# A change to a kernel

A Trainium2 kernel in raw Bass. Each change is traced through the code before it is run; then its result is given, and at the end why.

## The inputs

From the reference program:

~~~python
kernel_name = 'mk_pixart_resid_d1_seqx_r4_b9a11b'
~~~

The reference program's inputs, by name, type and shape:

~~~text
x: float32 [16, 256, 256]
ctx_1024: float32 [16, 120, 256]
condB_pt: float32 [16]
_lenS2: int32 [16]
L0_xcond_W_a: float32 [256, 256]
L0_xcond_W_c: float32 [256, 512]
L0_ffn_w12: float32 [8, 1024, 256]
L0_ffn_w3: float32 [8, 256, 512]
L0_ffn_gate_w: float32 [8, 256]
~~~

## The kernel

This version passes the check below. Parts that the changes do not touch are left out, as marked.

~~~python
import concourse.bass as bass
from concourse import mybir
from contextlib import ExitStack
F32 = mybir.dt.float32
F32R = mybir.dt.float32r
BF16 = mybir.dt.bfloat16
I32 = mybir.dt.int32
ACT = mybir.ActivationFunctionType
ALU = mybir.AluOpType
AX = mybir.AxisListType
ds = bass.ds
P = 128
NB = 16
QT = 2
D = 256
DC = D // P
L = 120
NE = 8
FH = 512
FC = FH // P
TOK = NB * QT * P
WINDOW, DEV_POW, MASKED, EPS = 16.0, 128.0, 1.0e9, 1.0e-5
META = D
IDCOL = META + NE
ROW = 272
CAP = TOK + P
XS_ROWS = NE * CAP + P
NBLK = 2 * TOK // P + NE - 1
TABW = 3
RT = 2 * QT
WE = DC * 2 * FH + FC * D
PC = 1024
EARLY = 6
LATE = NE - EARLY
WCH = 2 * PC
CHUNKS = EARLY * WE // WCH
LATEP = LATE * WE // PC
POOLP = 2
WALL = 2 * NE * WE
LATE0 = 2 * EARLY * WE
W2OFF = 2 * DC * 2 * FH
BIG = 3.0e38
CREDIT = 4
U = 4
PEEL = 8
def done(n):
    return CREDIT + 1 + n
def freed(n, ring):
    return CREDIT + 1 + n - ring
def landed(n, u):
    return (n - u) * (16 // U) + 16
def settle(engine, sem):
    engine.sem_inc(sem, 1)
def link(engine, instruction, sem, value):
    instruction.then_inc(sem, 1)
    engine.wait_ge(sem, value)
def build(nc, x_d, ctx_d, cond_d, len_d, wa_d, wc_d, w_d, gate_d, out_d):
    xs = nc.dram_tensor("expert_rows", [XS_ROWS, ROW], F32, kind="Internal").ap()
    x_v = x_d.rearrange("(b j p) d -> p b j d", j=QT, p=P)
    out_v = out_d[0:TOK, :].rearrange("(b j p) d -> p b j d", j=QT, p=P)
    with ExitStack() as ctx:
        def sem(name):
            return ctx.enter_context(nc.semaphore(name))
        def place(stack):
            return lambda name, shape, dt=F32: stack.enter_context(nc.sbuf_tensor(name, shape, dt))
        sb = place(ctx)
        ident = sb("ident", [P, P])
# ... lines 68 to 73 left out
            wall = sb("wall", [P, WALL], F32R)
# ... lines 75 to 94 left out
            vg = sb("vg", [L, 2, D])
            tS = sb("tS", [P, QT, L])
            ex = sb("ex", [P, QT, L])
            en = sb("en", [P, QT, L])
            eT = sb("eT", [L, QT, P])
# ... lines 100 to 107 left out
            keep = sb("keep", [P, L])
            bias = sb("bias", [P, L])
# ... lines 110 to 113 left out
            wst = sb("wst", [P, WCH])
# ... lines 115 to 119 left out
            h2T = sb("h2T", [P, QT, DC, P])
            xrow = sb("xrow", [P, U * QT, ROW])
            gw = sb("gw", [P, DC, NE])
# ... lines 123 to 128 left out
            tmin = sb("tmin", [P, QT])
            rsum = sb("rsum", [P, QT])
            rinv = sb("rinv", [P, QT])
# ... lines 132 to 134 left out
            rstd = sb("rstd", [P, U, 4])
            nmr = sb("nmr", [P, 2, 4])
            mhalf = sb("mhalf", [P, 4])
            sc = sb("sc", [P, RT, NE])
            m12 = sb("m12", [P, 2, RT])
            k12 = sb("k12", [P, 2, RT])
            dm = sb("dm", [P, RT])
# ... lines 142 to 144 left out
            rt = sb("rt", [P, RT, NE])
            rk = sb("rk", [P, RT, NE])
            oh = sb("oh", [P, 2, RT, NE])
# ... lines 148 to 165 left out
        def bank(name, shape, stack):
            return stack.enter_context(nc.psum_tensor(name, shape, F32))
# ... lines 168 to 182 left out
        score = psR[:, 0:RT * NE].rearrange("p (j e) -> p j e", e=NE)
# ... lines 184 to 189 left out
        s_w = sem("s_w")
# ... lines 191 to 208 left out
        s_h = sem("s_h")
        s_hTp = sem("s_hTp")
        s_hT = sem("s_hT")
        s_k = sem("s_k")
        s_v = sem("s_v")
        s_ms = sem("s_ms")
# ... lines 215 to 217 left out
        s_t = sem("s_t")
        s_ex = sem("s_ex")
        s_ri = sem("s_ri")
        s_en = sem("s_en")
        s_eTp = sem("s_eTp")
        s_eT = sem("s_eT")
        s_o = sem("s_o")
        s_th = sem("s_th")
        s_x2 = sem("s_x2")
        s_nmr = sem("s_nmr")
        s_h2 = sem("s_h2")
        s_h2Tp = sem("s_h2Tp")
        s_h2T = sem("s_h2T")
        s_g = sem("s_g")
        s_sc = sem("s_sc")
        s_dm = sem("s_dm")
        s_e2 = sem("s_e2")
# ... lines 235 to 239 left out
        s_r = sem("s_r")
        s_q = sem("s_q")
        s_whi = sem("s_whi")
        s_wlo = sem("s_wlo")
# ... lines 244 to 263 left out
        R_OPS, Q_OPS = 11, 6
        block = ctx.enter_context(nc.Block())
        def start(engine, *sems):
            for s in sems:
                engine.sem_inc(s, CREDIT)
        STEPS1 = NB + 6
        def here(n):
            return not isinstance(n, int) or 0 <= n < NB
        def pair(s, u):
            return u % 2 == 1 and here(s - 5)
        def numbered(s, u):
            return u % 2 == 0 and here(s - 6)
        def chunk(s, u):
            if not isinstance(s, int):
                return s // 2 if u % 2 == 0 else None
            return CHUNKS - 1 if s == NB + 2 else s // 2 if s % 2 == 0 and s < NB else None
        def phase1(engine, step):
            for s in range(PEEL):
                step(s, s % U)
            with engine.Fori(PEEL, NB - U + 1, U) as g:
                for u in range(U):
                    step(g + u, u)
            for s in range(NB, STEPS1):
                step(s, s % U)
        STEPS2 = NBLK + 2
        def exists(n):
            return not isinstance(n, int) or 0 <= n < NBLK
        def phase2(engine, step, peel):
            end = peel + (NBLK - peel) // U * U
            for i in range(peel):
                step(i, i % U)
            with engine.Fori(peel, end - U + 1, U) as g:
                for u in range(U):
                    step(g + u, (peel + u) % U)
            for i in range(end, STEPS2):
                step(i, i % U)
        def entry(b, column):
            return tab[0:1, ds(b, 1), column:column + 1].rearrange("a b c -> a (b c)")
        @block.sync
        def _(sp):
            sp.dma_start(cond[:, :], cond_d.rearrange("(a n) -> a n", a=1).to_broadcast([P, NB])).then_inc(s_pos, 16)
            sp.dma_start(leni[:, :], len_d.rearrange("(a n) -> a n", a=1).to_broadcast([P, NB])).then_inc(s_pos, 16)
            def load(b, u):
                if not isinstance(b, int) or b >= U:
                    sp.wait_ge(s_res[u], 4 * (b - u))
                    sp.wait_ge(s_h2, freed(b, U))
                    sp.wait_ge(s_v, freed(b, U))
                sp.dma_start(xt[:, u, :, :], x_v[:, ds(b, 1), :, :].rearrange("p b j d -> p (b j) d")).then_inc(s_x[u], 16)
                sp.dma_start(cx[:, u, :, :], ctx_d[:, ds(b, 1), :, :].rearrange("p b c l -> p (b c) l")).then_inc(s_cx[u], 16)
            def load_chunk(n):
                if not isinstance(n, int) or n > 0:
                    sp.wait_ge(s_wlo, freed(n, 1))
                sp.dma_start(wst[:, :], w_d[:, ds(n * WCH, WCH)]).then_inc(s_w, 16)
            def store(b, u):
                sp.wait_ge(s_x2, done(b))
                sp.dma_start(out_v[:, ds(b, 1), :, :].rearrange("p b j d -> p (b j) d"), xt[:, u, :, :]).then_inc(s_res[u], 16)
            load(0, 0)
            sp.dma_start(wa[:, :, :], wa_d).then_inc(s_mat, 16)
            sp.dma_start(wc[:, :, :], wc_d).then_inc(s_mat, 16)
            load_chunk(0)
            sp.dma_start(gw[:, :, :], gate_d).then_inc(s_mat, 16)
            for b in range(1, U):
                load(b, b)
# ... lines 327 to 335 left out
            for b in range(NB - U, NB):
                store(b, b % U)
            def load_late(q):
                sp.dma_start(late_raw[:, q, :], w_d[:, EARLY * WE + q * PC:EARLY * WE + (q + 1) * PC]).then_inc(s_late[q], 16)
            for q in range(LATEP - 2):
                load_late(q)
            sp.wait_ge(s_wlo, done(CHUNKS - 1))
            load_late(LATEP - 2)
            sp.wait_ge(s_h2, done(NB - 1))
            for u in range(U):
                sp.wait_ge(s_res[u], 16 * (NB // U))
            load_late(LATEP - 1)
            sp.dma_start(xs[NE * CAP:NE * CAP + P, :], tail[:, :]).then_inc(s_fill, 16)
            sp.dma_start(out_d[TOK:TOK + P, :], tail[:, 0:D]).then_inc(s_fill, 16)
            sp.wait_ge(s_tailrow, 1)
            for e in range(NE):
                r = sp.value_load(tailrow[0:1, e:e + 1], min_val=e * CAP, max_val=e * CAP + TOK)
                sp.dma_start(xs[ds(r, P), :], tail[:, :]).then_inc(s_fill, 16)
            sp.wait_ge(s_tab, 1)
            sp.wait_ge(s_scat, 64 * NB)
            sp.wait_ge(s_fill, 16 * (NE + 2))
            def load_block(b, u):
                r = sp.value_load(entry(b, 0), min_val=0, max_val=NE * CAP)
                sp.wait_ge(s_xtp, freed(b, U))
                sp.wait_ge(s_meta, freed(b, U))
                sp.dma_start(xb[:, u, :], xs[ds(r, P), :]).then_inc(s_xb[u], 16)
            for b in range(U):
                load_block(b, b)
# ... lines 364 to 370 left out
        def _(pool):
            start(pool, s_x2, s_rstd, s_rows)
            n = 0
            def made(instruction):
                nonlocal n
                n += 1
                link(pool, instruction, s_iota, n)
            exact = dict(allow_small_or_imprecise_dtypes=True)
            pool.iota(lidx[:, :], pattern=[[1, L]], base=0, channel_multiplier=0, **exact)
            pool.memset(mhalf[:, :], -0.5)
            pool.memset(ident[:, :], 0.0).then_inc(s_cst, 1)
            pool.iota(pcol[:, :], pattern=[[0, 1]], base=0, channel_multiplier=1, **exact).then_inc(s_cst, 1)
            pool.wait_ge(s_cst, 1)
# ... lines 384 to 400 left out
            def step(s, u):
                o, uo = s - 2, (u - 2) % U
                h_ = s - 3
                c, uc = s - 6, (u - 6) % U
                def scatter(k, j):
                    tile = uc % 2 * QT + j
                    pool.indirect_dma_start(
                        xs, bass.IndirectOffsetOnAxis(ap=idx[:, uc // 2, k, tile:tile + 1], axis=0),
                        xrow[:, uc * QT + j, :], None).then_inc(s_scat, 16)
                if isinstance(s, int) and s == STEPS1 - 2:
                    for q in range(POOLP):
                        pool.wait_ge(s_late_hi, q + 1)
                        pool.tensor_tensor(late[:, q, 1, :], late_raw[:, q, :], late[:, q, 0, :].bitcast(F32),
                                           ALU.subtract).then_inc(s_pool_lo, 1)
                lo, hi = (0 if here(s) else 2), (4 if here(h_) else 2)
                if lo < hi:
                    pool.wait_ge(s_ve, done(s))
                    pool.tensor_tensor(rstd[:, u, lo:hi], ve[:, lo:hi], mhalf[:, lo:hi], ALU.pow).then_inc(s_rstd, 1)
                if isinstance(s, int) and s == 0:
                    rest()
                if here(c):
                    if not isinstance(c, int) or 0 < c <= NB - U:
                        pool.wait_ge(s_scat, 64 * c)
                    if not isinstance(c, int) or c <= NB - U:
                        pool.sem_inc(s_rows, 1)
                    pool.wait_ge(s_idx, done(c))
                    settle(pool, s_settle_pool)
                    scatter(0, 0)
                    scatter(1, 0)
                if here(o):
                    pool.wait_ge(s_th, done(o))
                    pool.tensor_tensor(xt[:, uo, :, :], xt[:, uo, :, :], th[:, :, :], ALU.add).then_inc(s_x2, 1)
                if here(c):
                    scatter(0, 1)
                    scatter(1, 1)
            phase1(pool, step)
            def step2(i, u):
                k, uk = i - 2, (u - 2) % U
                if exists(k):
                    pool.wait_ge(s_yb, done(k))
                    if not isinstance(k, int) or k > 0:
                        pool.wait_ge(s_add, 16 * k)
                    settle(pool, s_settle_pool)
                    pool.indirect_dma_start(out_d, bass.IndirectOffsetOnAxis(ap=meta[:, uk, NE:NE + 1].bitcast(I32), axis=0),
                                            yb[:, uk % 2, :], None, compute_op=ALU.add).then_inc(s_add, 16)
            pool.wait_ge(s_fill, 16 * (NE + 2))
            for u in range(U):
# ... lines 448 to 450 left out
        def _(act):
            start(act, s_h, s_vg, s_eT, s_hT, s_h2T, s_e2, s_whi, s_th, s_ex, s_h2, s_xhi, s_hhi, s_sil, s_yb)
            act.wait_ge(s_gdev, 2)
            act.activation(gauss[:, :], gdev[:, :], ACT.Exp, scale=-1.0 / DEV_POW).then_inc(s_gauss, 1)
            act.wait_ge(s_gauss, 1)
            def late_hi(pieces):
                for q in pieces:
                    act.wait_ge(s_late[q], 16)
                    act.activation(late[:, q, 0, :], late_raw[:, q, :], ACT.Copy).then_inc(s_late_hi, 1)
            def step(s, u):
                a, ua = s - 1, (u - 1) % U
                o, uo = s - 2, (u - 2) % U
                h_, uh = s - 3, (u - 3) % U
                if isinstance(s, int) and s == NB + 3:
                    late_hi(range(LATEP // 2))
                if here(a):
                    act.wait_ge(s_hTp, done(a))
                    act.wait_ge(s_o, freed(a, 2))
                    act.activation(hT[:, ua % 2, :, :, :], psHT[:, :, :, :], ACT.Copy).then_inc(s_hT, 1)
                if here(o):
                    act.wait_ge(s_eTp, done(o))
                    act.wait_ge(s_o, freed(o, 1))
                    act.activation(eT[:, :, :], psSE[0:L, 2:4, :], ACT.Copy).then_inc(s_eT, 1)
                n = chunk(s, u)
                if n is not None:
                    act.wait_ge(s_w, 16 * n + 16)
                    act.activation(wall[:, ds(n * 2 * WCH, 2 * WCH)].rearrange("p (q h c) -> p q h c", h=2, c=PC)[:, :, 0, :],
                                   wst[:, :].rearrange("p (q c) -> p q c", c=PC), ACT.Copy).then_inc(s_whi, 1)
                if here(a):
                    act.wait_ge(s_t, done(a))
                    act.wait_ge(s_en, freed(a, 1))
                    for j in range(QT):
                        e = act.activation(ex[:, j, :], tS[:, j, :], ACT.Exp, bias=tmin[:, j:j + 1], scale=-1.0,
                                           accum_out=rsum[:, j:j + 1])
                    e.then_inc(s_ex, 1)
                if here(h_):
                    act.wait_ge(s_nmr, done(s))
                    act.wait_ge(s_rows, freed(h_, U - 1))
                    for j in range(QT):
                        norm = act.activation(xrow[:, uh * QT + j, 0:D], xt[:, uh, j, :], ACT.Identity,
                                              bias=nmr[:, u % 2, 2 + j:3 + j], scale=rstd[:, u, 2 + j:3 + j])
                    norm.then_inc(s_h2, 1)
                if here(o):
                    act.wait_ge(s_o, done(o))
                    act.wait_ge(s_x2, freed(o, 1))
                    act.activation(th[:, :, :], psO[:, :, :], ACT.Tanh).then_inc(s_th, 1)
                if here(s):
                    act.wait_ge(s_nmr, done(s))
                    act.wait_ge(s_hTp, freed(s, 2))
                    for j in range(QT):
                        norm = act.activation(h[:, u % 2, j, :], xt[:, u, j, :], ACT.Identity,
                                              bias=nmr[:, u % 2, j:j + 1], scale=rstd[:, u, j:j + 1])
                    norm.then_inc(s_h, 1)
                if pair(s, u):
                    act.wait_ge(s_dm, done(s - 4))
                    act.activation(e2[:, :], dm[:, :], ACT.Exp).then_inc(s_e2, 2)
                if here(s):
                    act.wait_ge(s_v, done(s))
                    act.wait_ge(s_o, freed(s, 2))
                    act.activation(vg[:, u % 2, :], psV[0:L, 0:D], ACT.Copy,
                                   scale=gauss[:, ds(s, 1)]).then_inc(s_vg, 1)
                if here(h_):
                    act.wait_ge(s_h2Tp, done(h_))
                    act.wait_ge(s_g, freed(h_, 1))
                    act.activation(h2T[:, :, :, :], psH2T[:, :, :, :], ACT.Copy).then_inc(s_h2T, 1)
            phase1(act, step)
            late_hi(range(LATEP // 2, LATEP))
            act.activation(unused[:, :], ident[:, 0:1], ACT.Silu)
            def step2(i, u):
                j, k, uk = i - 1, i - 2, (u - 2) % U
                if exists(i):
                    act.wait_ge(s_xtp, done(i))
                    act.wait_ge(s_hh, freed(i, 2))
                    act.activation(xt2[:, u % 2, 0, :, :], psX[:, 0:DC, :], ACT.Copy).then_inc(s_xhi, 1)
                if exists(k):
                    act.wait_ge(s_htp, done(k))
                    act.wait_ge(s_y, freed(k, 1))
                    act.activation(ht2[:, 0, :, :], psHH[:, :, :], ACT.Copy).then_inc(s_hhi, 1)
                if exists(j):
                    act.wait_ge(s_h1, done(j))
                    act.wait_ge(s_hid, freed(j, 1))
                    act.activation(sil[:, :], psH1[:, :], ACT.Silu).then_inc(s_sil, 1)
                if exists(k):
# ... lines 534 to 537 left out
                    act.activation(yb[:, uk % 2, :], psY[:, uk % 2, 0:D], ACT.Copy,
                                   scale=meta[:, uk, ds(e, 1)]).then_inc(s_yb, 1)
            phase2(act, step2, 4)
        @block.vector
        def _(dve):
# ... lines 543 to 549 left out
            link(dve, dve.tensor_tensor(last[:, :], last[:, :], lenf[:, :], ALU.min), s_mask, 3)
            link(dve, dve.tensor_scalar(gdev[:, :], cond[0:L, :], pcol[0:L, 0:1], None, ALU.subtract), s_gdev, 1)
            dve.tensor_tensor(gdev[:, :], gdev[:, :], gdev[:, :], ALU.mult).then_inc(s_gdev, 1)
            d8 = rank8[:, :].unsqueeze(1).to_broadcast([P, RT, NE])
            def wide(v):
                return v.unsqueeze(2).to_broadcast([P, RT, NE])
            def step(s, u):
                a = s - 1
                h_, uh = s - 3, (u - 3) % U
                route = pair(s, u)
                def r_after(n):
                    dve.wait_ge(s_r, R_OPS * (s - 5) + 2 * n)
                def q_after(n, r0):
                    dve.wait_ge(s_q, Q_OPS * r0 + 2 * n)
                if here(h_):
                    dve.wait_ge(s_x2, done(h_))
                    dve.bn_stats(bst[:, 2, :], xt[:, uh, 0, :]).then_inc(s_st2, 1)
                if here(h_):
                    dve.bn_stats(bst[:, 3, :], xt[:, uh, 1, :]).then_inc(s_st2, 1)
                if here(s):
                    dve.wait_ge(s_x[u], landed(s, u))
                    dve.bn_stats(bst[:, 0, :], xt[:, u, 0, :]).then_inc(s_st1, 1)
                    dve.bn_stats(bst[:, 1, :], xt[:, u, 1, :]).then_inc(s_st1, 1)
                if here(h_):
                    dve.wait_ge(s_st2, 4 * h_ + 2)
# ... lines 575 to 577 left out
                if route:
                    if isinstance(s, int) and s == 5:
                        dve.wait_ge(s_cst, 4)
                    dve.wait_ge(s_g, done(s - 4))
                    dve.tensor_copy(sc[:, :, :], score).then_inc(s_sc, 2)
                if numbered(s, u):
                    dve.wait_ge(s_p, done(s - 5))
                    dve.tensor_tensor(pe8[:, :, :], pos, ecap[:, :].unsqueeze(1).to_broadcast([P, RT, NE]),
                                      ALU.add).then_inc(s_pe, 2)
                if here(s):
                    dve.wait_ge(s_st1, 4 * s + 2)
# ... lines 589 to 591 left out
                if numbered(s, u):
                    dve.wait_ge(s_pe, done(s - 5))
                    dve.tensor_tensor(q8[:, :, :, :], oh[:, :, :, :],
                                      pe8[:, :, :].unsqueeze(1).to_broadcast([P, 2, RT, NE]), ALU.mult).then_inc(s_q, 2)
                if route:
                    dve.wait_ge(s_sc, done(s - 4))
                    dve.tensor_reduce(m12[:, 0, :], sc[:, :, :], AX.X, ALU.max).then_inc(s_r, 2)
                lo, hi = (0 if here(s) else 2), (4 if here(h_) else 2)
                if lo < hi:
# ... lines 601 to 605 left out
                    dve.tensor_scalar(ve[:, lo:hi], mv[:, u, lo:hi, 1:2].rearrange("p a b -> p (a b)"),
                                      EPS, None, ALU.add).then_inc(s_ve, 1)
                if route:
                    r_after(1)
                    dve.tensor_tensor(rt[:, :, :], sc[:, :, :], wide(m12[:, 0, :]), ALU.is_equal).then_inc(s_r, 2)
                if here(s):
                    dve.tensor_scalar(keep[:, :], lidx[:, :], first[:, ds(s, 1)], -1.0,
                                      ALU.is_ge, ALU.mult).then_inc(s_ms, 1)
                if route:
                    r_after(2)
                    dve.tensor_tensor(rk[:, :, :], rt[:, :, :], d8, ALU.mult).then_inc(s_r, 2)
                if numbered(s, u):
                    q_after(6, s - 6)
                    dve.wait_ge(s_rows, done(s - 8))
                    with nc.allow_low_precision(reason="sums of whole numbers below 2**24 are exact"):
                        dve.tensor_reduce(idx[:, (u - 6) % U // 2, :, :], q8[:, :, :, :], AX.X, ALU.add).then_inc(s_idx, 2)
                    q_after(5, s - 6)
                    dve.tensor_tensor(acc[:, :], acc[:, :], occs[:, :], ALU.add).then_inc(s_acc, 2)
                if here(s):
                    dve.wait_ge(s_ms, 3 * s + 1)
                    dve.scalar_tensor_tensor(out=keep[:, :], in0=lidx[:, :], scalar=last[:, ds(s, 1)], in1=keep[:, :],
                                             op0=ALU.is_le, op1=ALU.mult).then_inc(s_ms, 1)
                if route:
                    r_after(3)
                    dve.tensor_reduce(k12[:, 0, :], rk[:, :, :], AX.X, ALU.max).then_inc(s_r, 2)
                if lo < hi:
                    dve.wait_ge(s_rstd, done(s))
                    dve.scalar_tensor_tensor(out=nmr[:, u % 2, lo:hi], in0=mv[:, u, lo:hi, 0:1].rearrange("p a b -> p (a b)"),
                                             scalar=-1.0, in1=rstd[:, u, lo:hi], op0=ALU.mult, op1=ALU.mult).then_inc(s_nmr, 1)
                if route:
                    r_after(4)
                    dve.tensor_tensor(oh[:, 0, :, :], d8, wide(k12[:, 0, :]), ALU.is_equal).then_inc(s_r, 2)
                if here(a):
                    dve.wait_ge(s_s, done(a))
                    dve.wait_ge(s_ms, 3 * a + 3)
                    settle(dve, s_settle_dve)
                    for j in range(QT):
                        t = dve.tensor_tensor_reduce(out=tS[:, j, :], in0=psSE[:, j, 0:L], in1=bias[:, :],
                                                     scale=1.0, scalar=BIG, op0=ALU.add, op1=ALU.min,
                                                     accum_out=tmin[:, j:j + 1])
                    t.then_inc(s_t, 1)
                if route:
                    r_after(5)
                    dve.scalar_tensor_tensor(out=rt[:, :, :], in0=oh[:, 0, :, :], scalar=-BIG, in1=sc[:, :, :],
                                             op0=ALU.mult, op1=ALU.add).then_inc(s_r, 2)
                if route:
                    r_after(6)
                    dve.tensor_reduce(m12[:, 1, :], rt[:, :, :], AX.X, ALU.max).then_inc(s_r, 2)
                if route:
                    r_after(7)
                    dve.wait_ge(s_e2, done(s - 6))
                    dve.tensor_tensor(dm[:, :], m12[:, 1, :], m12[:, 0, :], ALU.subtract).then_inc(s_dm, 2)
                    dve.tensor_tensor(rk[:, :, :], rt[:, :, :], wide(m12[:, 1, :]), ALU.is_equal).then_inc(s_r, 2)
                if here(a):
                    dve.wait_ge(s_ex, done(a))
                    dve.reciprocal(rinv[:, :], rsum[:, :]).then_inc(s_ri, 1)
                if route:
                    r_after(8)
                    dve.tensor_tensor(rt[:, :, :], rk[:, :, :], d8, ALU.mult).then_inc(s_r, 2)
                if here(a):
                    dve.wait_ge(s_ri, a + 1)
                    dve.wait_ge(s_eTp, freed(a, 1))
                    dve.tensor_tensor(en[:, :, :], ex[:, :, :], rinv[:, :].unsqueeze(2).to_broadcast([P, QT, L]),
                                      ALU.mult).then_inc(s_en, 1)
                if route:
                    r_after(9)
                    dve.tensor_reduce(k12[:, 1, :], rt[:, :, :], AX.X, ALU.max).then_inc(s_r, 2)
                if here(s):
                    dve.wait_ge(s_ms, 3 * s + 2)
                    dve.wait_ge(s_k, done(s))
                    dve.wait_ge(s_s, freed(s, 1))
                    dve.tensor_tensor(kn[:, :, :], psK[:, :, 0:L],
                                      keep[:, :].unsqueeze(1).to_broadcast([P, DC, L]), ALU.mult).then_inc(s_kn, 1)
                if route:
                    r_after(10)
                    dve.tensor_tensor(oh[:, 1, :, :], d8, wide(k12[:, 1, :]), ALU.is_equal).then_inc(s_r, 2)
                if here(s):
                    dve.tensor_scalar(bias[:, :], keep[:, :], MASKED, MASKED, ALU.mult, ALU.add).then_inc(s_ms, 1)
                n = chunk(s, u)
                if n is not None:
                    dve.wait_ge(s_whi, done(n))
                    parts = wall[:, ds(n * 2 * WCH, 2 * WCH)].rearrange("p (q h c) -> p q h c", h=2, c=PC)
                    dve.tensor_tensor(parts[:, :, 1, :], wst[:, :].rearrange("p (q c) -> p q c", c=PC),
                                      parts[:, :, 0, :].bitcast(F32), ALU.subtract).then_inc(s_wlo, 1)
                if route:
                    r_after(11)
                    dve.tensor_tensor(occ[:, :, :], oh[:, 0, :, :], oh[:, 1, :, :], ALU.add).then_inc(s_occ, 2)
                    dve.wait_ge(s_e2, done(s - 4))
                    dve.tensor_scalar(den[:, :], e2[:, :], 1.0, None, ALU.add).then_inc(s_q, 2)
                    dve.tensor_tensor(rt[:, :, :], oh[:, 1, :, :], wide(e2[:, :]), ALU.mult).then_inc(s_q, 2)
                    q_after(1, s - 5)
                    dve.reciprocal(p1[:, :], den[:, :]).then_inc(s_q, 2)
                    q_after(2, s - 5)
                    dve.tensor_tensor(rk[:, :, :], rt[:, :, :], oh[:, 0, :, :], ALU.add).then_inc(s_q, 2)
                    dve.wait_ge(s_occ, done(s - 4))
                    dve.tensor_reduce(occs[:, :], occ[:, :, :].rearrange("p j e -> p e j"), AX.X, ALU.add).then_inc(s_q, 2)
                    dve.tensor_copy(xrow[:, (u - 5) % U * QT:(u - 5) % U * QT + RT, IDCOL:IDCOL + 1].bitcast(I32),
                                    tokid[:, ds(QT * (s - 5), RT)].unsqueeze(2))
                    q_after(4, s - 5)
                    dve.tensor_tensor(xrow[:, (u - 5) % U * QT:(u - 5) % U * QT + RT, META:META + NE], rk[:, :, :],
                                      wide(p1[:, :]), ALU.mult)
            phase1(dve, step)
            q = 0
            def t(instruction):
                nonlocal q
                q += 1
                link(dve, instruction, s_tc, q)
            dve.wait_ge(s_tot, 1)
            t(dve.tensor_copy(cnt[:, :], total[0:1, :]))
            dve.tensor_tensor(tailrow[:, :], cnt[:, :], ecap[0:1, :], ALU.add).then_inc(s_tailrow, 1)
            NJ = TOK // P
            t(dve.tensor_tensor(gt[:, :, :], cnt[:, :].unsqueeze(2).to_broadcast([1, NE, NJ]),
# ... lines 718 to 727 left out
            def column(c):
                return tab[:, :, c:c + 1].rearrange("a b c -> a (b c)")
# ... lines 730 to 733 left out
            dve.tensor_scalar(column(2), eb[:, :], float(2 * WE), None, ALU.mult)
            dve.tensor_scalar(column(0), rowb[:, :], float(NE * CAP), None, ALU.min).then_inc(s_tab, 1)
            for q in range(POOLP, LATEP):
                dve.wait_ge(s_late_hi, q + 1)
                dve.tensor_tensor(late[:, q, 1, :], late_raw[:, q, :], late[:, q, 0, :].bitcast(F32),
                                  ALU.subtract).then_inc(s_late_lo, 1)
            def step2(i, u):
                j, k = i - 1, i - 2
                if exists(i):
# ... lines 743 to 747 left out
                    dve.tensor_tensor(xt2[:, u % 2, 1, :, :], psX[:, 0:DC, :], xt2[:, u % 2, 0, :, :].bitcast(F32),
                                      ALU.subtract).then_inc(s_xlo, 1)
                if exists(k):
                    dve.wait_ge(s_hhi, done(k))
                    dve.tensor_tensor(ht2[:, 1, :, :], psHH[:, :, :], ht2[:, 0, :, :].bitcast(F32),
                                      ALU.subtract).then_inc(s_hlo, 1)
                if exists(j):
                    dve.wait_ge(s_sil, done(j))
                    dve.wait_ge(s_hh, done(j))
                    dve.wait_ge(s_htp, freed(j, 1))
                    dve.tensor_tensor(hid[:, :], sil[:, :], psH2[:, :], ALU.mult).then_inc(s_hid, 1)
            phase2(dve, step2, 4)
        @block.tensor
        def _(pe):
# ... lines 762 to 765 left out
            def step(s, u):
                a, ua = s - 1, (u - 1) % U
                o, uo = s - 2, (u - 2) % U
                h_, uh = s - 3, (u - 3) % U
                g_, ug = s - 4, (u - 4) % U
                def old_rows(j):
                    for c in range(DC):
                        pe.matmul(psO[:, j, :], hT[:, uo % 2, j, c, :], wc[:, DC + c, :], start=c == 0, stop=False)
                if here(a):
                    pe.wait_ge(s_h, done(a))
                    pe.wait_ge(s_hT, freed(a, 1))
                    for j in range(QT):
                        for c in range(DC):
                            mm = pe.transpose(psHT[:, j, c, :], h[:, ua % 2, j, c * P:(c + 1) * P], ident[:, :])
                    mm.then_inc(s_hTp, 1)
                if here(o):
                    pe.wait_ge(s_en, done(o))
                    for j in range(QT):
                        mm = pe.transpose(psSE[0:L, 2 + j, :], en[:, j, :], ident[:, :])
                    mm.then_inc(s_eTp, 1)
                if here(g_):
                    pe.wait_ge(s_h2T, done(g_))
                    if ug % 2 == 0:
                        pe.wait_ge(s_sc, done(s - 5))
                    for j in range(QT):
                        for c in range(DC):
                            mm = pe.matmul(score[:, ug % 2 * QT + j, :], h2T[:, j, c, :], gw[:, c, :],
                                           start=c == 0, stop=c == DC - 1)
                    mm.then_inc(s_g, 1)
                if numbered(s, u):
                    pe.wait_ge(s_occ, done(s - 5))
                    pe.wait_ge(s_acc, done(s - 7))
                    pe.matmul(pos, tri[:, :], occ[:, :, :], start=True, stop=False)
                    for j in range(RT - 1):
                        pe.matmul(pos[:, j + 1:RT, :], ones[:, :], occ[:, j:j + 1, :].to_broadcast([P, RT - 1 - j, NE]),
                                  start=False, stop=False)
                    pe.matmul(pos, ones[:, :], acc[:, :].unsqueeze(1).to_broadcast([P, RT, NE]),
                              start=False, stop=True).then_inc(s_p, 2)
                if here(o):
                    pe.wait_ge(s_th, freed(o, 1))
                    old_rows(0)
                if here(a):
                    pe.wait_ge(s_hT, done(a))
                    pe.wait_ge(s_kn, done(a))
                    if here(o):
                        pe.wait_ge(s_eT, done(o))
                    for j in range(QT):
                        for c in range(DC):
                            mm = pe.matmul(psSE[:, j, 0:L], hT[:, ua % 2, j, c, :], kn[:, c, :],
                                           start=c == 0, stop=c == DC - 1)
                    mm.then_inc(s_s, 1)
                if here(o):
                    pe.wait_ge(s_eT, done(o))
                    pe.matmul(psO[:, 0, :], eT[:, 0, :], vg[:, uo % 2, :], start=False, stop=True)
                    old_rows(1)
                    pe.matmul(psO[:, 1, :], eT[:, 1, :], vg[:, uo % 2, :], start=False, stop=True).then_inc(s_o, 1)
                if here(s):
                    pe.wait_ge(s_cx[u], landed(s, u))
                    pe.wait_ge(s_kn, freed(s, 1))
                    for m in range(DC):
                        for c in range(DC):
                            mm = pe.matmul(psK[:, m, 0:L], wa[:, c, m * P:(m + 1) * P], cx[:, u, c, :],
                                           start=c == 0, stop=c == DC - 1)
                    mm.then_inc(s_k, 1)
                    pe.wait_ge(s_vg, freed(s, 1))
                    for c in range(DC):
                        mm = pe.matmul(psV[0:L, 0:D], cx[:, u, c, :], wc[:, c, :], start=c == 0, stop=c == DC - 1)
                    mm.then_inc(s_v, 1)
                if here(h_):
                    pe.wait_ge(s_h2, done(h_))
                    pe.wait_ge(s_h2T, freed(h_, 1))
                    for j in range(QT):
                        for c in range(DC):
                            mm = pe.transpose(psH2T[:, j, c, :], xrow[:, uh * QT + j, c * P:(c + 1) * P], ident[:, :])
                    mm.then_inc(s_h2Tp, 1)
            phase1(pe, step)
            pe.wait_ge(s_acc, done(NB - 1))
            pe.matmul(total, ones[:, :], acc[:, :], start=True, stop=True).then_inc(s_tot, 1)
            pe.wait_ge(s_tab, 1)
            at_w12, at_w3, at_next = (pe.alloc_register(n) for n in ("at_w12", "at_w3", "at_next"))
# ... lines 846 to 848 left out
            def step2(i, u):
# ... lines 850 to 852 left out
                if exists(i):
                    pe.wait_ge(s_xb[u], landed(i, u))
                    pe.wait_ge(s_xlo, freed(i, 1))
                    for c in range(DC):
                        mm = pe.transpose(psX[:, c, :], xb[:, u, c * P:(c + 1) * P], ident[:, :])
                    mm.then_inc(s_xtp, 1)
                if exists(k):
                    pe.wait_ge(s_hid, done(k))
                    pe.wait_ge(s_hlo, freed(k, 1))
                    for c in range(FC):
                        mm = pe.transpose(psHH[:, c, :], hid[:, c * P:(c + 1) * P], ident[:, :])
                    mm.then_inc(s_htp, 1)
                if exists(j):
                    if isinstance(j, int) and j == 0:
# ... lines 867 to 899 left out
def kernel(x, ctx_1024, condB_pt, _lenS2, L0_xcond_W_a, L0_xcond_W_c, L0_ffn_w12, L0_ffn_w3, L0_ffn_gate_w):
# ... lines 901 to 903 left out
    def chunks(a):
        return a.reshape(-1, P, a.shape[-1]).transpose(1, 0, 2)
    x, cx, wa, wc = (np.asarray(v) for v in (x, ctx_1024, L0_xcond_W_a, L0_xcond_W_c))
    w12, w3, gw = (np.asarray(v) for v in (L0_ffn_w12, L0_ffn_w3, L0_ffn_gate_w))
# ... lines 908 to 921 left out
    args = [nc.dram_tensor(k, v.shape, mybir.dt.from_np(v.dtype), kind="ExternalInput").ap() for k, v in arrays.items()]
    out = nc.dram_tensor("out_rows", (TOK + P, D), F32, kind="ExternalOutput").ap()
# ... lines 924 to 927 left out
~~~

## The check

Each version is built for the chip and then run in the instruction-level simulator with its race detector on. The run must end, and the outputs must be finite and agree with the reference within bounds. A version can fail by a data race, a semaphore race, a deadlock, NaN or inf, wrong values, a read of memory that it has not written, or a refusal by the build. The simulator fills memory that was never written with NaN and refuses most reads of bytes that still belong to an earlier tile.

## Change 1, to the kernel above

~~~diff
--- before.py
+++ after.py
@@ -312,7 +312,7 @@
                 sp.dma_start(cx[:, u, :, :], ctx_d[:, ds(b, 1), :, :].rearrange("p b c l -> p (b c) l")).then_inc(s_cx[u], 16)
             def load_chunk(n):
                 if not isinstance(n, int) or n > 0:
-                    sp.wait_ge(s_wlo, freed(n, 1))
+                    sp.wait_ge(s_wlo, CREDIT + 2 * n)
                 sp.dma_start(wst[:, :], w_d[:, ds(n * WCH, WCH)]).then_inc(s_w, 16)
             def store(b, u):
                 sp.wait_ge(s_x2, done(b))
@@ -339,7 +339,7 @@
                 sp.dma_start(late_raw[:, q, :], w_d[:, EARLY * WE + q * PC:EARLY * WE + (q + 1) * PC]).then_inc(s_late[q], 16)
             for q in range(LATEP - 2):
                 load_late(q)
-            sp.wait_ge(s_wlo, done(CHUNKS - 1))
+            sp.wait_ge(s_wlo, CREDIT + 2 * CHUNKS)
             load_late(LATEP - 2)
             sp.wait_ge(s_h2, done(NB - 1))
             for u in range(U):
@@ -457,32 +457,34 @@
                 for q in pieces:
                     act.wait_ge(s_late[q], 16)
                     act.activation(late[:, q, 0, :], late_raw[:, q, :], ACT.Copy).then_inc(s_late_hi, 1)
+            def high(n, piece):
+                act.activation(wall[:, ds(n * 2 * WCH + piece * 2 * PC, PC)], wst[:, piece * PC:(piece + 1) * PC],
+                               ACT.Copy).then_inc(s_whi, 1)
             def step(s, u):
                 a, ua = s - 1, (u - 1) % U
                 o, uo = s - 2, (u - 2) % U
                 h_, uh = s - 3, (u - 3) % U
                 if isinstance(s, int) and s == NB + 3:
                     late_hi(range(LATEP // 2))
+                if here(o):
+                    act.wait_ge(s_eTp, done(o))
+                    act.wait_ge(s_o, freed(o, 1))
+                    act.activation(eT[:, :, :], psSE[0:L, 2:4, :], ACT.Copy).then_inc(s_eT, 1)
+                if here(a):
+                    act.wait_ge(s_nmr, done(a))
+                    act.wait_ge(s_hTp, freed(a, 2))
+                    for j in range(QT):
+                        norm = act.activation(h[:, ua % 2, j, :], xt[:, ua, j, :], ACT.Identity,
+                                              bias=nmr[:, ua % 2, j:j + 1], scale=rstd[:, ua, j:j + 1])
+                    norm.then_inc(s_h, 1)
+                n = chunk(s, u)
+                if n is not None:
+                    act.wait_ge(s_w, 16 * n + 16)
+                    high(n, 0)
                 if here(a):
                     act.wait_ge(s_hTp, done(a))
                     act.wait_ge(s_o, freed(a, 2))
                     act.activation(hT[:, ua % 2, :, :, :], psHT[:, :, :, :], ACT.Copy).then_inc(s_hT, 1)
-                if here(o):
-                    act.wait_ge(s_eTp, done(o))
-                    act.wait_ge(s_o, freed(o, 1))
-                    act.activation(eT[:, :, :], psSE[0:L, 2:4, :], ACT.Copy).then_inc(s_eT, 1)
-                n = chunk(s, u)
-                if n is not None:
-                    act.wait_ge(s_w, 16 * n + 16)
-                    act.activation(wall[:, ds(n * 2 * WCH, 2 * WCH)].rearrange("p (q h c) -> p q h c", h=2, c=PC)[:, :, 0, :],
-                                   wst[:, :].rearrange("p (q c) -> p q c", c=PC), ACT.Copy).then_inc(s_whi, 1)
-                if here(a):
-                    act.wait_ge(s_t, done(a))
-                    act.wait_ge(s_en, freed(a, 1))
-                    for j in range(QT):
-                        e = act.activation(ex[:, j, :], tS[:, j, :], ACT.Exp, bias=tmin[:, j:j + 1], scale=-1.0,
-                                           accum_out=rsum[:, j:j + 1])
-                    e.then_inc(s_ex, 1)
                 if here(h_):
                     act.wait_ge(s_nmr, done(s))
                     act.wait_ge(s_rows, freed(h_, U - 1))
@@ -494,13 +496,15 @@
                     act.wait_ge(s_o, done(o))
                     act.wait_ge(s_x2, freed(o, 1))
                     act.activation(th[:, :, :], psO[:, :, :], ACT.Tanh).then_inc(s_th, 1)
-                if here(s):
-                    act.wait_ge(s_nmr, done(s))
-                    act.wait_ge(s_hTp, freed(s, 2))
+                if n is not None:
+                    high(n, 1)
+                if here(a):
+                    act.wait_ge(s_t, done(a))
+                    act.wait_ge(s_en, freed(a, 1))
                     for j in range(QT):
-                        norm = act.activation(h[:, u % 2, j, :], xt[:, u, j, :], ACT.Identity,
-                                              bias=nmr[:, u % 2, j:j + 1], scale=rstd[:, u, j:j + 1])
-                    norm.then_inc(s_h, 1)
+                        e = act.activation(ex[:, j, :], tS[:, j, :], ACT.Exp, bias=tmin[:, j:j + 1], scale=-1.0,
+                                           accum_out=rsum[:, j:j + 1])
+                    e.then_inc(s_ex, 1)
                 if pair(s, u):
                     act.wait_ge(s_dm, done(s - 4))
                     act.activation(e2[:, :], dm[:, :], ACT.Exp).then_inc(s_e2, 2)
@@ -553,6 +557,11 @@
             d8 = rank8[:, :].unsqueeze(1).to_broadcast([P, RT, NE])
             def wide(v):
                 return v.unsqueeze(2).to_broadcast([P, RT, NE])
+            def low(n, piece):
+                dve.wait_ge(s_whi, CREDIT + 2 * n + piece + 1)
+                parts = wall[:, ds(n * 2 * WCH + piece * 2 * PC, 2 * PC)]
+                dve.tensor_tensor(parts[:, PC:2 * PC], wst[:, piece * PC:(piece + 1) * PC], parts[:, 0:PC].bitcast(F32),
+                                  ALU.subtract).then_inc(s_wlo, 1)
             def step(s, u):
                 a = s - 1
                 h_, uh = s - 3, (u - 3) % U
@@ -635,6 +644,21 @@
                 if route:
                     r_after(4)
                     dve.tensor_tensor(oh[:, 0, :, :], d8, wide(k12[:, 0, :]), ALU.is_equal).then_inc(s_r, 2)
+                n = chunk(s, u)
+                if n is not None:
+                    low(n, 0)
+                if route:
+                    r_after(5)
+                    dve.scalar_tensor_tensor(out=rt[:, :, :], in0=oh[:, 0, :, :], scalar=-BIG, in1=sc[:, :, :],
+                                             op0=ALU.mult, op1=ALU.add).then_inc(s_r, 2)
+                if route:
+                    r_after(6)
+                    dve.tensor_reduce(m12[:, 1, :], rt[:, :, :], AX.X, ALU.max).then_inc(s_r, 2)
+                if route:
+                    r_after(7)
+                    dve.wait_ge(s_e2, done(s - 6))
+                    dve.tensor_tensor(dm[:, :], m12[:, 1, :], m12[:, 0, :], ALU.subtract).then_inc(s_dm, 2)
+                    dve.tensor_tensor(rk[:, :, :], rt[:, :, :], wide(m12[:, 1, :]), ALU.is_equal).then_inc(s_r, 2)
                 if here(a):
                     dve.wait_ge(s_s, done(a))
                     dve.wait_ge(s_ms, 3 * a + 3)
@@ -645,31 +669,8 @@
                                                      accum_out=tmin[:, j:j + 1])
                     t.then_inc(s_t, 1)
                 if route:
-                    r_after(5)
-                    dve.scalar_tensor_tensor(out=rt[:, :, :], in0=oh[:, 0, :, :], scalar=-BIG, in1=sc[:, :, :],
-                                             op0=ALU.mult, op1=ALU.add).then_inc(s_r, 2)
-                if route:
-                    r_after(6)
-                    dve.tensor_reduce(m12[:, 1, :], rt[:, :, :], AX.X, ALU.max).then_inc(s_r, 2)
-                if route:
-                    r_after(7)
-                    dve.wait_ge(s_e2, done(s - 6))
-                    dve.tensor_tensor(dm[:, :], m12[:, 1, :], m12[:, 0, :], ALU.subtract).then_inc(s_dm, 2)
-                    dve.tensor_tensor(rk[:, :, :], rt[:, :, :], wide(m12[:, 1, :]), ALU.is_equal).then_inc(s_r, 2)
-                if here(a):
-                    dve.wait_ge(s_ex, done(a))
-                    dve.reciprocal(rinv[:, :], rsum[:, :]).then_inc(s_ri, 1)
-                if route:
                     r_after(8)
                     dve.tensor_tensor(rt[:, :, :], rk[:, :, :], d8, ALU.mult).then_inc(s_r, 2)
-                if here(a):
-                    dve.wait_ge(s_ri, a + 1)
-                    dve.wait_ge(s_eTp, freed(a, 1))
-                    dve.tensor_tensor(en[:, :, :], ex[:, :, :], rinv[:, :].unsqueeze(2).to_broadcast([P, QT, L]),
-                                      ALU.mult).then_inc(s_en, 1)
-                if route:
-                    r_after(9)
-                    dve.tensor_reduce(k12[:, 1, :], rt[:, :, :], AX.X, ALU.max).then_inc(s_r, 2)
                 if here(s):
                     dve.wait_ge(s_ms, 3 * s + 2)
                     dve.wait_ge(s_k, done(s))
@@ -677,19 +678,26 @@
                     dve.tensor_tensor(kn[:, :, :], psK[:, :, 0:L],
                                       keep[:, :].unsqueeze(1).to_broadcast([P, DC, L]), ALU.mult).then_inc(s_kn, 1)
                 if route:
+                    r_after(9)
+                    dve.tensor_reduce(k12[:, 1, :], rt[:, :, :], AX.X, ALU.max).then_inc(s_r, 2)
+                if here(s):
+                    dve.wait_ge(s_t, done(a))
+                    dve.tensor_scalar(bias[:, :], keep[:, :], MASKED, MASKED, ALU.mult, ALU.add).then_inc(s_ms, 1)
+                if route:
                     r_after(10)
                     dve.tensor_tensor(oh[:, 1, :, :], d8, wide(k12[:, 1, :]), ALU.is_equal).then_inc(s_r, 2)
-                if here(s):
-                    dve.tensor_scalar(bias[:, :], keep[:, :], MASKED, MASKED, ALU.mult, ALU.add).then_inc(s_ms, 1)
-                n = chunk(s, u)
-                if n is not None:
-                    dve.wait_ge(s_whi, done(n))
-                    parts = wall[:, ds(n * 2 * WCH, 2 * WCH)].rearrange("p (q h c) -> p q h c", h=2, c=PC)
-                    dve.tensor_tensor(parts[:, :, 1, :], wst[:, :].rearrange("p (q c) -> p q c", c=PC),
-                                      parts[:, :, 0, :].bitcast(F32), ALU.subtract).then_inc(s_wlo, 1)
+                if here(a):
+                    dve.wait_ge(s_ex, done(a))
+                    dve.reciprocal(rinv[:, :], rsum[:, :]).then_inc(s_ri, 1)
                 if route:
                     r_after(11)
                     dve.tensor_tensor(occ[:, :, :], oh[:, 0, :, :], oh[:, 1, :, :], ALU.add).then_inc(s_occ, 2)
+                if here(a):
+                    dve.wait_ge(s_ri, a + 1)
+                    dve.wait_ge(s_eTp, freed(a, 1))
+                    dve.tensor_tensor(en[:, :, :], ex[:, :, :], rinv[:, :].unsqueeze(2).to_broadcast([P, QT, L]),
+                                      ALU.mult).then_inc(s_en, 1)
+                if route:
                     dve.wait_ge(s_e2, done(s - 4))
                     dve.tensor_scalar(den[:, :], e2[:, :], 1.0, None, ALU.add).then_inc(s_q, 2)
                     dve.tensor_tensor(rt[:, :, :], oh[:, 1, :, :], wide(e2[:, :]), ALU.mult).then_inc(s_q, 2)
@@ -704,6 +712,8 @@
                     q_after(4, s - 5)
                     dve.tensor_tensor(xrow[:, (u - 5) % U * QT:(u - 5) % U * QT + RT, META:META + NE], rk[:, :, :],
                                       wide(p1[:, :]), ALU.mult)
+                if n is not None:
+                    low(n, 1)
             phase1(dve, step)
             q = 0
             def t(instruction):
@@ -771,27 +781,11 @@
                 def old_rows(j):
                     for c in range(DC):
                         pe.matmul(psO[:, j, :], hT[:, uo % 2, j, c, :], wc[:, DC + c, :], start=c == 0, stop=False)
-                if here(a):
-                    pe.wait_ge(s_h, done(a))
-                    pe.wait_ge(s_hT, freed(a, 1))
-                    for j in range(QT):
-                        for c in range(DC):
-                            mm = pe.transpose(psHT[:, j, c, :], h[:, ua % 2, j, c * P:(c + 1) * P], ident[:, :])
-                    mm.then_inc(s_hTp, 1)
                 if here(o):
                     pe.wait_ge(s_en, done(o))
                     for j in range(QT):
                         mm = pe.transpose(psSE[0:L, 2 + j, :], en[:, j, :], ident[:, :])
                     mm.then_inc(s_eTp, 1)
-                if here(g_):
-                    pe.wait_ge(s_h2T, done(g_))
-                    if ug % 2 == 0:
-                        pe.wait_ge(s_sc, done(s - 5))
-                    for j in range(QT):
-                        for c in range(DC):
-                            mm = pe.matmul(score[:, ug % 2 * QT + j, :], h2T[:, j, c, :], gw[:, c, :],
-                                           start=c == 0, stop=c == DC - 1)
-                    mm.then_inc(s_g, 1)
                 if numbered(s, u):
                     pe.wait_ge(s_occ, done(s - 5))
                     pe.wait_ge(s_acc, done(s - 7))
@@ -804,21 +798,35 @@
                 if here(o):
                     pe.wait_ge(s_th, freed(o, 1))
                     old_rows(0)
+                if here(g_):
+                    pe.wait_ge(s_h2T, done(g_))
+                    if ug % 2 == 0:
+                        pe.wait_ge(s_sc, done(s - 5))
+                    for j in range(QT):
+                        for c in range(DC):
+                            mm = pe.matmul(score[:, ug % 2 * QT + j, :], h2T[:, j, c, :], gw[:, c, :],
+                                           start=c == 0, stop=c == DC - 1)
+                    mm.then_inc(s_g, 1)
+                if here(a):
+                    pe.wait_ge(s_h, done(a))
+                    pe.wait_ge(s_hT, freed(a, 1))
+                    for j in range(QT):
+                        for c in range(DC):
+                            mm = pe.transpose(psHT[:, j, c, :], h[:, ua % 2, j, c * P:(c + 1) * P], ident[:, :])
+                    mm.then_inc(s_hTp, 1)
+                if here(o):
+                    pe.wait_ge(s_eT, done(o))
+                    pe.matmul(psO[:, 0, :], eT[:, 0, :], vg[:, uo % 2, :], start=False, stop=True)
+                    old_rows(1)
+                    pe.matmul(psO[:, 1, :], eT[:, 1, :], vg[:, uo % 2, :], start=False, stop=True).then_inc(s_o, 1)
                 if here(a):
                     pe.wait_ge(s_hT, done(a))
                     pe.wait_ge(s_kn, done(a))
-                    if here(o):
-                        pe.wait_ge(s_eT, done(o))
                     for j in range(QT):
                         for c in range(DC):
                             mm = pe.matmul(psSE[:, j, 0:L], hT[:, ua % 2, j, c, :], kn[:, c, :],
                                            start=c == 0, stop=c == DC - 1)
                     mm.then_inc(s_s, 1)
-                if here(o):
-                    pe.wait_ge(s_eT, done(o))
-                    pe.matmul(psO[:, 0, :], eT[:, 0, :], vg[:, uo % 2, :], start=False, stop=True)
-                    old_rows(1)
-                    pe.matmul(psO[:, 1, :], eT[:, 1, :], vg[:, uo % 2, :], start=False, stop=True).then_inc(s_o, 1)
                 if here(s):
                     pe.wait_ge(s_cx[u], landed(s, u))
                     pe.wait_ge(s_kn, freed(s, 1))
~~~

### Trace

1. The hunks, in order.
- Sync: `load_chunk` waits `s_wlo` at `CREDIT + 2 * n`; the late load waits `CREDIT + 2 * CHUNKS`.
- Scalar: `high(n, piece)` splits the copy of `wst` into `wall`. The step order becomes eT(o), h(a), high 0, hT(a), xrow norm, th(o), high 1, ex(a), e2, vg(s), h2T. `h` is now made for `a`, one step later.
- Vector: `low(n, piece)` splits the subtraction. Routing ops 6 to 8 move before `tS`; kn, bias, reciprocal and en move among ops 9 to 11; bias gains a wait on `s_t`.
- Tensor: eTp, pos, old_rows(0), score, hTp, psO, psSE scores, K, V, h2Tp.

2. Weight counts. WE = 2048 + 1024 = 3072, so CHUNKS = 6·3072/2048 = 9. Chunks 0 to 7 fall on steps 0, 2, ..., 14 and chunk 8 on step 18. Each adds 2 to `s_whi` and 2 to `s_wlo`. For n = 0 `low` waits 5 and 6; for n = 4, 13 and 14; for n = 8, 21 and 22. `load_chunk(1)` waits 6, after both lows of chunk 0; `load_chunk(8)` waits 20. The late load waits 22, the final value. The credit of 4 in `s_wlo` is implied by the former `freed(n, 1)`. `wst` is thus not overwritten before both pieces are read.

3. Addresses. Old piece q stood at `n*4096 + q*2048`, high half first, low half 1024 later. `high` writes `n*2 * WCH + piece*2*PC` for PC columns; `low` writes `parts[:, PC:2 * PC]`. These are the same columns. Output stays F32R and the input is bitcast to F32 as before, a legal ScalarE and VectorE form. Can a hidden phase-two wait still use the old count? Even if it does, `pe.wait_ge(s_tab, 1)` follows every `low` on the in-order Vector queue.

4. Is the delayed `h` reading a slot of `nmr` already rewritten? At step s it reads `nmr[:, ua % 2]`; Vector rewrites that slot at s+1. Vector passes `dve.wait_ge(s_ex, done(a))` in step s, and ex(a) follows h(a) on the Scalar queue, which the Trainium skill calls strict FIFO. At step 1, h(0) reads slot 0; Vector writes slot 0 at step 2, after ex(0). At step 16, h(15) reads slot 1 and the write of slot 1 comes at step 17, after ex(15). `rstd` has four slots, so its reuse is farther away. `xt` of that block is altered by Pool only after th(o) at step a+2-relative, behind h on Scalar.

5. That last phrase, made exact: block b gets h at Scalar step b+1 and th at step b+2; Pool adds after `s_th`. The order holds.

6. Deadlock, step s. Tensor eTp needs en(o) from Vector s-1. Pos needs occ from s-1 and acc from s-2. old_rows(0) needs th from s-1; score needs h2T from s-1 and sc from s-1. Scalar eT(o) needs eTp; h(a) needs nmr(s-1); high 0 needs the DMA. Tensor hTp(a) then gets h(a), and Scalar hT(a) follows. Vector reaches nmr(s) with only score, pos and Pool's rstd; Pool's rstd comes before its scatter. low 0 needs high 0, which depends on nothing later in Vector's step.

Scalar's norm then has nmr(s), and `s_rows` comes from Pool before its idx wait. th(o) needs s_o, whose eT(o) is done. Vector's `tS` needs s_s(a), after hT(a) and kn(s-1). ex follows, then the reciprocal; kn(s) needs K, issued after s_s. e2 needs dm, which precedes `tS`; low 1 needs high 1, which precedes ex. No cycle appears in the printed lines, at step 0, at a middle step such as 10, or at 18.

7. Bias wait at s = 0: `done(-1)` is 4. Is `s_t` credited? `act.wait_ge(s_t, done(a))` demands 5 for a = 0 after one increment, so four units come from a credit in the omitted Vector start. The wait passes. For s = 9 it demands 13, and `tS(8)` was issued earlier in the same step. Then `tS`'s read of `bias` ends before the overwrite.

8. Vector routing chain. The `s_r` order is still max, rt, rk, k12, oh0, rt, m12, rk, rt, k12, oh1. Each `r_after` from 1 to 11 therefore names its direct predecessor. `rinv`, `keep` and `tmin` keep their waits: `s_ri`, `s_ms` 3s+2 and `s_t`; `rsum` and `ex` are guarded by `s_en`.

9. The removed conditional wait `s_eT` before the psSE scores: does Tensor write that bank during Scalar's eT read? The psO block is now in front and waits `s_eT, done(o)` under the same `here(o)`. The next eTp waits en(a), which follows Vector's read of psSE. Closed for that bank.

10. psO: groups 0 and 1 share a tensor of 2·256 fp32. Between old_rows(0) and its finishing matmul now stand score and hTp, which write psR and psHT. Neither is a psO write, so its `has_written` bits survive. `vg(o)` is covered by the earlier wait `s_vg, freed(s, 1)` in step o+1.

11. pos before score: at even s, Vector reads `pos` after `s_p`, while Tensor may go on to write `score`. Score waits only `s_h2T` and `s_sc` of step s-1, so neither orders it after the pe8 read. The old order put score first, and the next score waited on h2T, which follows nmr(s) and hence pe8. If `pos` lay in psR's bank this would be a bank collision from step 6 on, by the Trainium skill's rule on two engines in one bank. The definition of `pos` is left out. The visible phase-one PSUM tensors are psHT, psSE, psO, psK, psV, psH2T and psR, seven names against eight banks, so a separate bank is possible; the printed lines show no shared one.

12. The unseen sync loop still waits for completion of chunk n-1, now at the end of Vector's step.

13. Weighing: counts, slots and order all close in print. The riskiest new access is h(a)'s late read of `nmr`, closed by `dve.wait_ge(s_ex, done(a))`. The one open place is the bank of `pos`, which would give a data race. The forecast is a pass.

Verdict before the run: it passes the check (chance of passing: 72 in 100).

### Result

The version passed the check.

## Why change 1 passed

A near version failed with a data race:

~~~text
RaceCondition: Single-core race (core 0)
WRITE(bias) without proper synchronization with prior op READ(bias) which is DVE instruction #29, but this WRITE is only synchronized with DVE instructions through #25.
Prior Instruction I-1836 : DVE TENSOR_TENSOR_REDUCE_ADD_MIN out=[dt.float32@tS_set+120:[[240, 128], [1, 120]], dt.float32@tmin_set+1:[[2, 128], [1, 1]]] in=[dt.float32@psSE_set+128:[[512, 128], [1, 120]], dt.float32@bias_set:[[120, 128], [1, 120]], 300000000000000000000000000000000000000, 1] isa_opcode=174 verify=True op_name=TENSOR_TENSOR_REDUCE_ADD_MIN rd1_en=True subdim=0 shape=CustomDveShape.TTSS imm2=0.0 row=1 perf_max=0 stateful=False 
[cut]
~~~

From that version to this one:

~~~diff
--- before.py
+++ after.py
@@ -682,4 +682,5 @@
                     dve.tensor_reduce(k12[:, 1, :], rt[:, :, :], AX.X, ALU.max).then_inc(s_r, 2)
                 if here(s):
+                    dve.wait_ge(s_t, done(a))
                     dve.tensor_scalar(bias[:, :], keep[:, :], MASKED, MASKED, ALU.mult, ALU.add).then_inc(s_ms, 1)
                 if route:
~~~

The place that could most easily break is the earlier rewrite of `bias`. In the kernel before the change, the write followed `dve.wait_ge(s_ex, done(a))` and `dve.wait_ge(s_ri, a + 1)`. Scalar raises `s_ex` only after `act.wait_ge(s_t, done(a))`, so both waits implied that the `tS` reductions, which read `bias`, had finished. The change puts the `bias` write ahead of those waits, and `dve.wait_ge(s_t, done(a))` replaces them directly. `t.then_inc(s_t, 1)` sits on the second reduction.

The near version lacks exactly that line. Its message names a WRITE of `bias` against a READ by DVE instruction #29, synchronised only through #25. The reader is the reduction writing `tS_set+120`, the j = 1 half.

The remaining waits between do not help: `s_ms` at `3 * s + 2` precedes `tS`, while `s_k` and `s_s` come from Tensor, which raises them without having waited for that step's `tS`. In routing steps `r_after(9)` waits on an operation issued after `tS`, so the raced step is likely one without routing; the message does not name it.

The deciding rule, that Vector program order alone does not order this write after the read, comes from the message. The Trainium skill warns of same-engine read-after-write; it gives no such measurement for this write-after-read. Whether the near version harms a chip is not run.

The trace in hindsight. The forecast was right. Step 7 decided it: `done(8)` is 13, and the wait orders the `bias` write after `tS`. It did not say which former waits the move gave up.

Step 1 is inexact in "move among ops 9 to 11": the reciprocal and `en` now stand after op 11, the `oh[:, 1, :, :]` write, and `en` also after `occ`.

Step 6 is false in "with only score, pos and Pool's rstd": before `nmr`, Vector also waits on `s_x2`, `s_x` and `s_rows`.

Step 10 is false for the last block in "covered by the earlier wait `s_vg, freed(s, 1)` in step o+1": for o = 15, step 16 skips the `here(s)` block. There `s_eT, done(15)` covers it, since eT(15) follows vg(15) on Scalar.

Steps 7, 11 and 12 lean on left-out lines. The pass settles the `s_t` credit and, for the simulator only, the doubt over `pos`.

To carry over. When a write is moved up on the same Vector queue, list the waits it used to stand behind and check that a remaining or added wait still proves the earlier read of that buffer finished, also in the steps where conditional waits are absent.
